# A change to a kernel

A Trainium2 kernel in Tile for eight cores. Each change is traced through the code before it is run; then its result is given, and at the end why.

## The inputs

From the reference program:

~~~python
kernel_name = 'mk_flamingo_gated_d2_seqx_r4_5016f5'
~~~

The reference program's inputs, by name, type and shape, before any split over the cores:

~~~text
x: bfloat16 [8, 256, 512]
ctx_2048: bfloat16 [8, 256, 512]
g_xattn: bfloat16 [2]
g_ffn: bfloat16 [2]
L0_xattn_Wh: bfloat16 [4, 128, 128]
L0_xattn_wg_w: bfloat16 [512, 512]
L0_xattn_wo_w: bfloat16 [512, 512]
L0_xattn_gn_gamma: bfloat16 [512]
L0_xattn_gn_beta: bfloat16 [512]
L0_ffn_W_up: bfloat16 [512, 512]
L0_ffn_W_down: bfloat16 [512, 512]
L0_ffn_W_gate: bfloat16 [8, 512]
L0_ffn_W_expert: bfloat16 [512, 512]
L1_ffn_w_gate: bfloat16 [512, 64]
L1_ffn_w_shared_up: bfloat16 [512, 256]
L1_ffn_w_shared_down: bfloat16 [128, 512]
L1_ffn_w_up: bfloat16 [64, 512, 128]
L1_ffn_w_down: bfloat16 [64, 64, 512]
~~~

## The kernel

This version passes the check below.

~~~python
from contextlib import ExitStack
import ml_dtypes
import numpy as np
import concourse.bass as bass
from concourse import mybir
BF = mybir.dt.bfloat16
HF = mybir.dt.float16
F32 = mybir.dt.float32
ALU = mybir.AluOpType
ACT = mybir.ActivationFunctionType
AX = mybir.AxisListType
NC8 = [list(range(8))]
D = 512
NE = 64
NPAIR = 33
GUARD_ENGINES = (mybir.EngineType.PE, mybir.EngineType.Activation, mybir.EngineType.DVE)
NWARM = 60
SC = float(1.0 / np.sqrt(32.0))
def input_shard_spec():
    return {"x": (None, ("core_a", "core_b", "hbm"), None)}
def _tables():
    S, H = 256, 4
    gam = 1.0 - 2.0 ** (-5.0 - np.arange(H, dtype=np.float64))
    idx = np.arange(S, dtype=np.float64)
    expo = idx[None, :] - idx[:, None]
    Dm = np.where(expo[None] <= 0, gam[:, None, None] ** expo[None], 0.0)
    Dn = Dm / np.sqrt(Dm.sum(-1))[:, None, :]
    Dn = Dn / np.sqrt(128.0)
    dn = np.zeros((8, 128, 256), np.float32)
    for c in range(8):
        dn[c] = Dn[:, 32 * c : 32 * c + 32, :].reshape(128, 256)
    pre = np.zeros((8, 4, 2, 8, 256), np.float32)
    b = np.arange(8)
    for c in range(8):
        for half in range(2):
            bp = 4 * half + np.arange(4)
            for R in range(8):
                m = (bp[:, None] < b[None, :]) | ((bp[:, None] == b[None, :]) & (R < c))
                pre[c, :, half, R, :] = np.repeat(m.astype(np.float32), 32, axis=1)
    p = np.arange(128)
    tri = ((p[:, None] < p[None, :]) & (p[:, None] // 32 == p[None, :] // 32)).astype(np.float32)
    bind = (p[:, None] // 32 == np.arange(4)[None, :]).astype(np.float32)
    return dn, pre, tri, bind
def kernel(tc, ins, outs):
    nc = tc.nc
    V, S, G, PE, SY = nc.vector, nc.scalar, nc.gpsimd, nc.tensor, nc.sync
    dn, pre, tri, bind = _tables()
    bf = ml_dtypes.bfloat16
    dn_d = nc.inline_tensor(dn, name="dn_tab")
    pre_d = nc.inline_tensor(pre.astype(bf), name="pre_tab")
    cst_d = nc.inline_tensor(np.concatenate([np.eye(128, dtype=np.float32), tri, bind], axis=1).astype(bf), name="cst_tab")
    idh_d = nc.inline_tensor(np.eye(128, dtype=np.float16), name="idh_tab")
    pid = nc.sync.partition_id()
    S.preload_act_table_set("exp_and_others")
    with ExitStack() as st:
        pool = st.enter_context(tc.sbuf_pool(name="sb", bufs=1))
        work = st.enter_context(tc.sbuf_pool(name="wk", bufs=2))
        ps = st.enter_context(tc.psum_pool(name="ps", bufs=2))
        psu = st.enter_context(tc.psum_pool(name="psu", bufs=4))
        acc = st.enter_context(tc.psum_pool(name="acc", bufs=1))
        dram = st.enter_context(tc.tile_pool(name="dr", bufs=1, space=bass.MemoryType.DRAM))
        stA = st.enter_context(ExitStack())
        pa_ = stA.enter_context(tc.sbuf_pool(name="sba", bufs=1))
        small = [False]
        nbank = [0]
        def bank(dt=F32, n=512, name="bk"):
            nbank[0] += 1
            if small[0] or nbank[0] % 3 == 0:
                return ps.tile([128, n], dt, name=name, tag="bk")
            return psu.tile([128, n], dt, name=name, tag="up")
        def big_bank(name):
            return psu.tile([128, 512], F32, name=name, tag="up")
        def evac2(out, in_, n):
            V.tensor_copy(out[:, 0 : n // 2], in_[:, 0 : n // 2])
            S.copy(out[:, n // 2 : n], in_[:, n // 2 : n])
        warm = pa_.tile([128, D], BF, name="warm")
        V.memset(warm[:], 0.0)
        def warm_up(n, cols=256):
            pw_ = acc.tile([128, D], F32, name="pwarm", tag="y1")
            for _ in range(n):
                PE.matmul(out=pw_[:, 0:cols], lhsT=warm[:, 0:128], rhs=warm[:, 0:cols], start=True, stop=True)
        cst = pool.tile([128, 260], BF, name="cst")
        idh = pool.tile([128, 128], HF, name="idh")
        xb = pa_.tile([128, 2, D], BF, name="xb")
        ctx = pa_.tile([128, 16, D], BF, name="ctx")
        wh = pa_.tile([128, 4, 128], BF, name="wh")
        wg = pa_.tile([128, 4, D], BF, name="wg")
        wo = pa_.tile([128, 4, D], BF, name="wo")
        wup = pa_.tile([128, 4, D], BF, name="wup")
        wdn = pa_.tile([128, 4, D], BF, name="wdn")
        wex = pa_.tile([128, 4, D], BF, name="wex")
        wgt = pa_.tile([8, D], BF, name="wgt")
        cown = pool.tile([128, 2, D], BF, name="cown")
        dnm = pa_.tile([128, 256], F32, name="dnm")
        prem = pool.tile([4, 2, 8, 256], BF, name="prem")
        gam = pa_.tile([128, D], BF, name="gam")
        bet = pa_.tile([128, D], BF, name="bet")
        gates = pool.tile([128, 4], BF, name="gates")
        wgate1 = pool.tile([128, 4, NE], BF, name="wgate1")
        wsu = pool.tile([128, 4, 256], BF, name="wsu")
        wup1 = pool.tile([128, NE, 4, 128], BF, name="wup1")
        def ktile(w):
            return w[:, :].rearrange("(k p) d -> p k d", p=128)
        def bcast(v, n):
            return v[:].rearrange("(o n) -> o n", o=1).to_broadcast([128, n])
        SY.dma_start(out=xb[:], in_=ins["x"][:, :, :].rearrange("b j d -> (b j) d").rearrange("(t p) d -> p t d", p=128))
        SY.dma_start(out=idh[:], in_=idh_d[:, :])
        SY.dma_start(out=cst[:], in_=cst_d[:, :])
        SY.dma_start(out=wh[:], in_=ins["L0_xattn_Wh"][:, :, :].rearrange("h d e -> d h e"))
        cf = ins["ctx_2048"][:, :, :].rearrange("b s d -> (b s) d").rearrange("(q p) d -> p q d", p=128)
        for i in range(4):
            SY.dma_start(out=ctx[:, 4 * i : 4 * i + 4, :], in_=cf[:, 4 * i : 4 * i + 4, :])
        SY.dma_start(out=dnm[:], in_=dn_d[bass.ds(pid, 1), :, :].rearrange("o p t -> (o p) t"))
        SY.dma_start(out=wg[:], in_=ktile(ins["L0_xattn_wg_w"]))
        SY.dma_start(out=gam[:], in_=bcast(ins["L0_xattn_gn_gamma"], D))
        SY.dma_start(out=bet[:], in_=bcast(ins["L0_xattn_gn_beta"], D))
        SY.dma_start(out=gates[:, 0:2], in_=bcast(ins["g_xattn"], 2))
        SY.dma_start(out=gates[:, 2:4], in_=bcast(ins["g_ffn"], 2))
        SY.dma_start(out=wo[:], in_=ktile(ins["L0_xattn_wo_w"]))
        SY.dma_start(out=wup[:], in_=ktile(ins["L0_ffn_W_up"]))
        SY.dma_start(out=wdn[:], in_=ktile(ins["L0_ffn_W_down"]))
        SY.dma_start(out=wex[:], in_=ktile(ins["L0_ffn_W_expert"]))
        SY.dma_start(out=wgt[:], in_=ins["L0_ffn_W_gate"][:, :])
        for T in range(2):
            SY.dma_start(out=cown[:, T, :], in_=ins["ctx_2048"][4 * T : 4 * T + 4, bass.ds(pid * 32, 32), :])
        SY.dma_start(out=wgate1[:], in_=ins["L1_ffn_w_gate"][:, :].rearrange("(p k) e -> p k e", k=4))
        SY.dma_start(out=prem[:], in_=pre_d[bass.ds(pid, 1), :, :, :, :].rearrange("o b h r t -> (o b) h r t"))
        SY.dma_start(out=wsu[:], in_=ins["L1_ffn_w_shared_up"][:, :].rearrange("(p k) e -> p k e", k=4))
        upv = ins["L1_ffn_w_up"][:, :, :].rearrange("e (p k) h -> p e k h", k=4)
        for i in range(8):
            SY.dma_start(out=wup1[:, 8 * i : 8 * i + 8, :, :], in_=upv[:, 8 * i : 8 * i + 8, :, :])
        ident = cst[:, 0:128]
        trim = cst[:, 128:256]
        bindm = cst[:, 256:260]
        nhalf = pool.tile([128, 2], F32, name="nhalf")
        G.memset(nhalf[:], -0.5)
        one4 = pool.tile([4, 1], BF, name="one4")
        G.memset(one4[:], 1.0)
        warm_up(14)
        def ln_stats(src, eps, name):
            st6 = work.tile([128, 6], F32, name=name + "s")
            mv = work.tile([128, 2], F32, name=name + "m")
            rs = work.tile([128, 1], F32, name=name + "r")
            V.bn_stats(out=st6[:], in_=src)
            V.bn_aggr(out=mv[:], in_=st6[:])
            V.tensor_scalar(out=rs[:], in0=mv[:, 1:2], scalar1=eps, scalar2=None, op0=ALU.add)
            G.tensor_tensor(out=rs[:], in0=rs[:], in1=nhalf[:, 0:1], op=ALU.pow)
            return mv, rs
        def layernorm(src, out, name):
            mv, rs = ln_stats(src, 1e-5, name)
            V.tensor_scalar(out=out, in0=src, scalar1=mv[:, 0:1], scalar2=rs[:], op0=ALU.subtract, op1=ALU.mult)
        def transpose_tile(src, dst, strided=False, name="ptt"):
            pt = bank(HF, 1024, name)
            for k in range(4):
                a = src[:, k::4] if strided else src[:, k * 128 : (k + 1) * 128]
                PE.transpose(out=pt[:, k * 128 : k * 128 + 128], in_=a, identity=idh[:])
            evac2(dst.rearrange("p k t -> p (k t)"), pt, 512)
        xf = pa_.tile([128, 2, D], F32, name="xf")
        xT1 = pa_.tile([128, 2, 4, 128], HF, name="xT1")
        for T in range(2):
            xn1 = work.tile([128, D], HF, name="xn")
            layernorm(xb[:, T, :], xn1[:], "l1")
            transpose_tile(xn1, xT1[:, T])
        G.tensor_copy(xf[:], xb[:])
        pw = bank(BF, 1024, "pw")
        whT = pa_.tile([128, 4, 128], BF, name="whT")
        for h in range(4):
            PE.transpose(out=pw[:, h * 128 : h * 128 + 128], in_=wh[:, h, :], identity=ident)
        evac2(whT[:].rearrange("p h e -> p (h e)"), pw, 512)
        pm = bank()
        mh = pa_.tile([128, 4, 128], BF, name="mh")
        for h in range(4):
            PE.matmul(out=pm[:, h * 128 : h * 128 + 128], lhsT=whT[:, h, :], rhs=whT[:, h, :], start=True, stop=True)
        evac2(mh[:].rearrange("p h e -> p (h e)"), pm, 512)
        qT = pa_.tile([128, 4, 256], BF, name="qT")
        for T in range(2):
            pq = bank()
            for h in range(4):
                PE.matmul(out=pq[:, h * 128 : h * 128 + 128], lhsT=mh[:, h, :], rhs=xT1[:, T, h, :], start=True, stop=True)
            V.tensor_copy(qT[:, 0:2, T * 128 : T * 128 + 128], pq[:, 0:256].rearrange("p (h t) -> p h t", h=2))
            S.copy(qT[:, 2:4, T * 128 : T * 128 + 128], pq[:, 256:512].rearrange("p (h t) -> p h t", h=2))
        ctxT = pa_.tile([128, 4, 8, 256], BF, name="ctxT")
        psc = acc.tile([128, 256], F32, name="psc", tag="y0")
        def scores(b):
            for h in range(4):
                PE.matmul(
                    out=psc[32 * h : 32 * h + 32, :], lhsT=qT[:, h, b * 32 : b * 32 + 32], rhs=ctxT[:, h, b, :],
                    start=b == 0, stop=b == 7, tile_position=(0, 32 * h),
                )
        for b in range(8):
            pt = bank(BF, 1024, "ptc")
            for h in range(4):
                for th in range(2):
                    PE.transpose(
                        out=pt[:, h * 256 + th * 128 : h * 256 + th * 128 + 128],
                        in_=ctx[:, 2 * b + th, h * 128 : h * 128 + 128], identity=ident,
                    )
            V.tensor_copy(ctxT[:, 0:2, b, :], pt[:, 0:512].rearrange("p (h t) -> p h t", h=2))
            S.copy(ctxT[:, 2:4, b, :], pt[:, 512:1024].rearrange("p (h t) -> p h t", h=2))
            if b:
                scores(b - 1)
        scores(7)
        am = pa_.tile([128, 256], F32, name="am")
        am1 = pa_.tile([128, 256], F32, name="am1")
        ab = pa_.tile([128, 256], BF, name="ab")
        V.tensor_tensor(out=am[:], in0=psc[:], in1=dnm[:], op=ALU.mult)
        V.tensor_scalar(out=am1[:], in0=am[:], scalar1=1.0, scalar2=None, op0=ALU.max)
        V.scalar_tensor_tensor(out=ab[:], in0=am[:], scalar=-1.0, in1=am1[:], op0=ALU.mult, op1=ALU.max)
        Wg_ = pa_.tile([128, 2, D], HF, name="Wg_")
        Wb_ = pa_.tile([128, 2, D], HF, name="Wb_")
        for T in range(2):
            pg = bank()
            for k in range(4):
                PE.matmul(out=pg[:], lhsT=xT1[:, T, k, :], rhs=wg[:, k, :], start=k == 0, stop=k == 3)
            wr = work.tile([128, D], HF, name="wr")
            S.activation(out=wr[:], in_=pg[:], func=ACT.Relu)
            V.tensor_tensor(out=Wg_[:, T, :], in0=wr[:], in1=gam[:], op=ALU.mult)
            V.tensor_tensor(out=Wb_[:, T, :], in0=wr[:], in1=bet[:], op=ALU.mult)
        pa = bank(BF, 1024, "pa")
        for th in range(2):
            PE.transpose(out=pa[:, th * 128 : th * 128 + 128], in_=ab[:, th * 128 : th * 128 + 128], identity=ident)
        aT = pa_.tile([128, 2, 128], BF, name="aT")
        evac2(aT[:].rearrange("p a b -> p (a b)"), pa, 256)
        oT = pa_.tile([128, 2, 4, 128], BF, name="oT")
        for T in range(2):
            po = bank()
            for h in range(4):
                for b in range(4):
                    for th in range(2):
                        PE.matmul(
                            out=po[:, h * 128 + b * 32 : h * 128 + b * 32 + 32],
                            lhsT=ctx[:, 2 * (4 * T + b) + th, h * 128 : h * 128 + 128], rhs=aT[:, th, h * 32 : h * 32 + 32],
                            start=th == 0, stop=th == 1,
                        )
            evac2(oT[:, T].rearrange("p h t -> p (h t)"), po, 512)
        wupT = pa_.tile([128, 4, D], BF, name="wupT")
        wdnT = pa_.tile([128, 4, D], BF, name="wdnT")
        for src, dst in ((wup, wupT), (wdn, wdnT)):
            for kk in range(2):
                pt = bank(BF, 1024, "ptw")
                for k2 in range(2):
                    for o in range(4):
                        PE.transpose(
                            out=pt[:, k2 * 512 + o * 128 : k2 * 512 + o * 128 + 128],
                            in_=src[:, o, (2 * kk + k2) * 128 : (2 * kk + k2) * 128 + 128], identity=ident,
                        )
                evac2(dst[:, 2 * kk : 2 * kk + 2, :].rearrange("p k o -> p (k o)"), pt, 1024)
        wgtT = pa_.tile([128, 4, 8], BF, name="wgtT")
        pt = bank(BF, 1024, "ptg")
        for k in range(4):
            PE.transpose(out=pt[:, k * 8 : k * 8 + 8], in_=wgt[:, k * 128 : k * 128 + 128], identity=ident[0:8, 0:8])
        S.copy(wgtT[:].rearrange("p k e -> p (k e)"), pt[:, 0:32])
        v1 = pool.tile([128, 4, 8, 33], BF, name="v1")
        G.memset(v1[:, :, :, 32:33], 1.0)
        pt = bank(BF, 1024, "ptv")
        for k in range(4):
            for T in range(2):
                PE.transpose(out=pt[:, k * 256 + T * 128 : k * 256 + T * 128 + 128], in_=cown[:, T, k * 128 : k * 128 + 128], identity=ident)
        for k in range(4):
            S.copy(v1[:, k, :, 0:32], pt[:, k * 256 : k * 256 + 256].rearrange("p (g c) -> p g c", g=8))
        kmax = pool.tile([4, 2], F32, name="kmax")
        for T in range(2):
            sq = work.tile([128, D], BF, name="sq")
            G.tensor_tensor(out=sq[:], in0=cown[:, T, :], in1=cown[:, T, :], op=ALU.mult)
            pn = bank()
            PE.matmul(out=pn[0:4, :], lhsT=bindm, rhs=sq[:], start=True, stop=True)
            V.reduce_max(out=kmax[:, T : T + 1], in_=pn[0:4, :], axis=AX.X)
        tg = pool.tile([128, 4], F32, name="tg")
        V.tensor_scalar(out=tg[:], in0=gates[:], scalar1=2.0, scalar2=80.0, op0=ALU.mult, op1=ALU.min)
        S.activation(out=tg[:], in_=tg[:], func=ACT.Exp)
        V.tensor_scalar(out=tg[:], in0=tg[:], scalar1=1.0, scalar2=None, op0=ALU.add)
        V.reciprocal(out=tg[:], in_=tg[:])
        V.tensor_scalar(out=tg[:], in0=tg[:], scalar1=-2.0, scalar2=1.0, op0=ALU.mult, op1=ALU.add)
        wyT = pa_.tile([128, 2, 4, 128], HF, name="wyT")
        x1 = pa_.tile([128, 2, D], F32, name="x1")
        pOs = []
        for T in range(2):
            pO = bank()
            pOs.append(pO)
            for h in range(4):
                PE.matmul(out=pO[:, h * 128 : h * 128 + 128], lhsT=oT[:, T, h, :], rhs=wh[:, h, :], start=True, stop=True)
        wys = []
        for T in range(2):
            mvo, rso = ln_stats(pOs[T][:], 1e-3, "lo")
            nmr = work.tile([128, 1], F32, name="nmr")
            V.scalar_tensor_tensor(out=nmr[:], in0=mvo[:, 0:1], scalar=-1.0, in1=rso[:], op0=ALU.mult, op1=ALU.mult)
            z = work.tile([128, D], HF, name="z")
            S.activation(out=z[:], in_=pOs[T][:], func=ACT.Identity, scale=rso[:], bias=nmr[:])
            wy = work.tile([128, D], HF, name="xn")
            V.tensor_tensor(out=z[:], in0=z[:], in1=Wg_[:, T, :], op=ALU.mult)
            V.tensor_tensor(out=wy[:], in0=z[:], in1=Wb_[:, T, :], op=ALU.add)
            wys.append(wy)
        for T in range(2):
            transpose_tile(wys[T], wyT[:, T])
        for T in range(2):
            p_ = bank()
            for k in range(4):
                PE.matmul(out=p_[:], lhsT=wyT[:, T, k, :], rhs=wo[:, k, :], start=k == 0, stop=k == 3)
            V.scalar_tensor_tensor(out=x1[:, T, :], in0=p_[:], scalar=tg[:, 0:1], in1=xf[:, T, :], op0=ALU.mult, op1=ALU.add)
        xT2 = pa_.tile([128, 2, 4, 128], HF, name="xT2")
        uT = pa_.tile([128, 2, 4, 128], HF, name="uT")
        x2 = pool.tile([128, 2, D], F32, name="x2")
        qb = pool.tile([128, 2, D], HF, name="qb")
        for T in range(2):
            xn2 = work.tile([128, D], HF, name="xn")
            layernorm(x1[:, T, :], xn2[:], "l2")
            transpose_tile(xn2, xT2[:, T])
        def ffn(T):
            pl = bank()
            for k in range(4):
                PE.matmul(out=pl[:, 0:8], lhsT=xT2[:, T, k, :], rhs=wgtT[:, k, :], start=k == 0, stop=k == 3)
            t8 = work.tile([128, 8], F32, name="t8")
            V.max(out=t8[:], in_=pl[:, 0:8])
            e2 = work.tile([128, 1], F32, name="e2")
            V.tensor_tensor(out=e2[:], in0=t8[:, 1:2], in1=t8[:, 0:1], op=ALU.subtract)
            S.activation(out=e2[:], in_=e2[:], func=ACT.Exp)
            r1 = work.tile([128, 1], F32, name="r1")
            V.tensor_scalar(out=r1[:], in0=e2[:], scalar1=1.0, scalar2=None, op0=ALU.add)
            V.reciprocal(out=r1[:], in_=r1[:])
            rw = work.tile([128, 1], F32, name="rw")
            V.scalar_tensor_tensor(out=rw[:], in0=e2[:], scalar=r1[:], in1=r1[:], op0=ALU.mult, op1=ALU.add)
            V.tensor_tensor(out=rw[:], in0=rw[:], in1=tg[:, 2:3], op=ALU.mult)
            pu = bank()
            for o in range(4):
                for k in range(4):
                    PE.matmul(out=pu[:, o * 128 : o * 128 + 128], lhsT=wupT[:, k, o * 128 : o * 128 + 128], rhs=xT2[:, T, k, :], start=k == 0, stop=k == 3)
            pe_ = bank()
            for k in range(4):
                PE.matmul(out=pe_[:], lhsT=xT2[:, T, k, :], rhs=wex[:, k, :], start=k == 0, stop=k == 3)
            ud = uT[:, T].rearrange("p k t -> p (k t)")
            V.tensor_scalar(out=ud[:, 0:256], in0=pu[:, 0:256], scalar1=0.0, scalar2=None, op0=ALU.max)
            S.activation(out=ud[:, 256:512], in_=pu[:, 256:512], func=ACT.Relu)
            V.scalar_tensor_tensor(out=x1[:, T, :], in0=pe_[:], scalar=rw[:], in1=x1[:, T, :], op0=ALU.mult, op1=ALU.add)
            pd = bank()
            for k in range(4):
                PE.matmul(out=pd[:], lhsT=uT[:, T, k, :], rhs=wdnT[:, k, :], start=k == 0, stop=k == 3)
            V.scalar_tensor_tensor(out=x2[:, T, :], in0=pd[:], scalar=tg[:, 2:3], in1=x1[:, T, :], op0=ALU.mult, op1=ALU.add)
            layernorm(x2[:, T, :], qb[:, T, :], "l3")
        ffn(0)
        ffn(1)
        warm_up(NWARM)
        small[0] = True
        stA.close()
        pb_ = st.enter_context(tc.sbuf_pool(name="sbb", bufs=1, reuse_waits="tile"))
        wdn1 = pb_.tile([128, NPAIR, D], BF, name="wdn1")
        SY.dma_start(out=wdn1[:, 32, :], in_=ins["L1_ffn_w_shared_down"][:, :])
        dnv = ins["L1_ffn_w_down"][:, :, :].rearrange("(j e2) h d -> (e2 h) j d", e2=2)
        for i in range(4):
            SY.dma_start(out=wdn1[:, 8 * i : 8 * i + 8, :], in_=dnv[:, 8 * i : 8 * i + 8, :])
        rT = pb_.tile([128, 2, 4, 128], HF, name="rT")
        x3 = pb_.tile([128, 2, D], F32, name="x3")
        xT4 = pb_.tile([128, 2, 4, 128], HF, name="xT4")
        every = [pb_.tile([4, 8, NE], BF, name="every%d" % T) for T in range(2)]
        gt = [pb_.tile([128, 32, 128], BF, name="gt%d" % T) for T in range(2)]
        hT = [pb_.tile([128, NPAIR, 128], BF, name="hT%d" % T) for T in range(2)]
        flags = pool.tile([1, 2], mybir.dt.int32, name="flags")
        def score_bound(T):
            sq = work.tile([128, D], BF, name="sq")
            V.tensor_tensor(out=sq[:], in0=qb[:, T, :], in1=qb[:, T, :], op=ALU.mult)
            pn = bank()
            PE.matmul(out=pn[0:4, :], lhsT=bindm, rhs=sq[:], start=True, stop=True)
            qm = work.tile([4, 2], F32, name="qm")
            V.reduce_max(out=qm[:, 0:1], in_=pn[0:4, :], axis=AX.X)
            pr_ = work.tile([4, 1], BF, name="prd")
            V.tensor_tensor(out=pr_[:], in0=qm[:, 0:1], in1=kmax[:, T : T + 1], op=ALU.mult)
            pf = bank()
            PE.matmul(out=pf[0:1, 0:1], lhsT=pr_[:], rhs=one4[:], start=True, stop=True)
            V.tensor_scalar(out=flags[:, T : T + 1], in0=pf[0:1, 0:1], scalar1=4900.0 * 32.0, scalar2=None, op0=ALU.is_gt)
        def normalise(T, pr):
            for i in range(2):
                prv = pr[i][:, 0:264].rearrange("p (m c) -> p m c", c=33)
                rc = work.tile([128, 8], F32, name="rc")
                V.reciprocal(out=rc[:], in_=prv[:, :, 32])
                V.tensor_tensor(
                    out=rT[:, T, 2 * i : 2 * i + 2, :].rearrange("p m (g c) -> p (m g) c", c=32), in0=prv[:, :, 0:32],
                    in1=rc[:].rearrange("p (m o) -> p m o", o=1).to_broadcast([128, 8, 32]), op=ALU.mult,
                )
        def pr_banks():
            return [acc.tile([128, 512], F32, name="pr%d" % i, tag="y%d" % i) for i in range(2)]
        def scoresT(T, g4, nt, nmb=None, pk=None):
            sl = slice(32 * g4, 32 * g4 + 32)
            if pk is None:
                pk = big_bank("pk")
            PE.matmul(out=pk[:], lhsT=cown[sl, T, nt * 128 : nt * 128 + 128], rhs=qb[sl, T, :], start=True, stop=nmb is None, tile_position=(32 * g4, 0))
            if nmb is not None:
                for mt in range(4):
                    PE.matmul(out=pk[:, mt * 128 : mt * 128 + 128], lhsT=nmb[:, mt, :], rhs=ident, start=False, stop=mt == 3)
            return pk
        def weighted(T, g4, pT, pr):
            for mt in range(4):
                o = (mt % 2) * 132 + g4 * 33
                for nt in range(4):
                    PE.matmul(out=pr[mt // 2][:, o : o + 33], lhsT=pT[:, nt, mt * 128 : mt * 128 + 128], rhs=v1[:, nt, 4 * T + g4, :], start=nt == 0, stop=nt == 3)
        def attend_true_max(T):
            pr = pr_banks()
            pq = bank()
            nmb = pb_.tile([128, 4, 128], BF, name="nmb", bufs=1)
            pT = pb_.tile([128, 4, D], BF, name="pTs", bufs=1)
            mx = work.tile([128, 1], F32, name="mx", bufs=1)
            for g4 in range(4):
                sl = slice(32 * g4, 32 * g4 + 32)
                for mt in range(4):
                    PE.matmul(out=pq[:], lhsT=qb[sl, T, mt * 128 : mt * 128 + 128], rhs=cown[sl, T, :], start=True, stop=True, tile_position=(32 * g4, 0))
                    V.reduce_max(out=mx[:], in_=pq[:], axis=AX.X)
                    V.tensor_scalar(out=mx[:], in0=mx[:], scalar1=-1.0, scalar2=None, op0=ALU.mult)
                    V.tensor_copy(nmb[:, mt, :], mx[:].to_broadcast([128, 128]))
                for nt in range(4):
                    pk = scoresT(T, g4, nt, nmb, pq)
                    S.activation(out=pT[:, nt, :], in_=pk[:], func=ACT.Exp, scale=SC)
                weighted(T, g4, pT, pr)
            normalise(T, pr)
        def guard(T):
            rv = nc.values_load(flags[0:1, T : T + 1], engines=GUARD_ENGINES, min_val=0, max_val=1)
            with tc.If(rv > 0):
                attend_true_max(T)
        class Attend:
            AHEAD = 4
            def __init__(self, T):
                self.T, self.pr, self.pk, self.pT, self.n, self.issued, self.ready = T, None, {}, None, 0, 0, []
            def issue(self, upto):
                while self.issued < min(upto, 16):
                    self.pk[self.issued] = scoresT(self.T, self.issued // 4, self.issued % 4)
                    self.issued += 1
            def weigh(self):
                if self.pr is None:
                    self.pr = pr_banks()
                for g4, pT in self.ready:
                    weighted(self.T, g4, pT, self.pr)
                self.ready = []
            def run(self, upto):
                while self.n < upto:
                    i = self.n
                    if i % 4 == 0:
                        self.pT = work.tile([128, 4, D], BF, name="pT")
                    self.issue(i + 1)
                    S.activation(out=self.pT[:, i % 4, :], in_=self.pk.pop(i)[:], func=ACT.Exp, scale=SC)
                    self.issue(i + 1 + self.AHEAD)
                    self.n += 1
                    if self.n % 4 == 0:
                        self.ready.append((i // 4, self.pT))
                    if self.pr is not None or upto == 16:
                        self.weigh()
                if upto == 16:
                    normalise(self.T, self.pr)
        def after_attention(T):
            pt = bank(HF, 1024, "ptr")
            for mt in range(4):
                PE.transpose(out=pt[:, mt * 128 : mt * 128 + 128], in_=rT[:, T, mt, :], identity=idh[:])
            V.scalar_tensor_tensor(out=x3[:, T, :], in0=pt[:, 0:512], scalar=tg[:, 1:2], in1=x2[:, T, :], op0=ALU.mult, op1=ALU.add)
            xn4 = work.tile([128, D], HF, name="xn")
            layernorm(x3[:, T, :], xn4[:], "l4")
            transpose_tile(xn4, xT4[:, T], strided=True)
        def routing(T):
            pl = bank()
            for k in range(4):
                PE.matmul(out=pl[:, 0:NE], lhsT=xT4[:, T, k, :], rhs=wgate1[:, k, :], start=k == 0, stop=k == 3)
            lgt = work.tile([128, NE], F32, name="lgt")
            V.tensor_copy(lgt[:], pl[:, 0:NE])
            m8 = work.tile([128, 8], F32, name="m8")
            sel = work.tile([128, NE], BF, name="sel")
            V.max(out=m8[:], in_=lgt[:])
            V.tensor_scalar(out=sel[:], in0=lgt[:], scalar1=m8[:, 5:6], scalar2=None, op0=ALU.is_ge)
            pc = bank()
            PE.matmul(out=pc[0:4, 0:NE], lhsT=bindm, rhs=sel[:], start=True, stop=True)
            cnt = work.tile([4, NE], BF, name="cnt")
            V.tensor_copy(cnt[:], pc[0:4, 0:NE])
            with tc.collective(replica_groups=NC8, shared_outs=[every[T][:]], sems=1) as cc:
                (recv,) = cc.sems
                cc.remote_dma_broadcast_einops(every[T][:], cnt[:], remote_sem=recv, repeat="R p f -> S p R f")
                cc.wait_inc(recv, 16, acquire=[every[T][:]])
            sg = work.tile([128, NE], F32, name="sg")
            if T == 0:
                S.activation(out=sg[:], in_=lgt[:], func=ACT.Exp, scale=-1.0)
                V.tensor_scalar(out=sg[:], in0=sg[:], scalar1=1.0, scalar2=None, op0=ALU.add)
                V.reciprocal(out=sg[:], in_=sg[:])
                V.tensor_tensor(out=sg[:], in0=sg[:], in1=sel[:], op=ALU.mult)
            else:
                S.activation(out=sg[:], in_=lgt[:], func=ACT.Tanh, scale=0.5)
                V.scalar_tensor_tensor(out=sg[:], in0=sg[:], scalar=1.0, in1=sel[:], op0=ALU.add, op1=ALU.mult)
            sw = work.tile([128, 1], F32, name="sw")
            V.reduce_sum(out=sw[:], in_=sg[:], axis=AX.X)
            V.reciprocal(out=sw[:], in_=sw[:])
            V.tensor_scalar(out=sg[:], in0=sg[:], scalar1=sw[:], scalar2=None, op0=ALU.mult)
            return sel, sg
        def routing_b(T, sel, sg):
            pp = bank()
            PE.matmul(out=pp[:, 0:NE], lhsT=trim, rhs=sel[:], start=True, stop=False)
            for half in range(T + 1):
                for R in range(8):
                    PE.matmul(
                        out=pp[:, 0:NE], lhsT=prem[:, half, R, T * 128 : T * 128 + 128], rhs=every[half][:, R, :],
                        start=False, stop=half == T and R == 7,
                    )
            wt = work.tile([128, NE], BF, name="wt")
            V.scalar_tensor_tensor(out=wt[:], in0=pp[:, 0:NE], scalar=256.0, in1=sg[:], op0=ALU.is_lt, op1=ALU.mult)
            pt = bank(BF, 1024, "ptw2")
            PE.transpose(out=pt[0:NE, 0:128], in_=wt[:], identity=ident)
            wT = work.tile([NE, 128], BF, name="wT")
            V.tensor_copy(wT[:], pt[0:NE, 0:128])
            wTd = dram.tile([NE, 128], BF, name="wTd%d" % T)
            SY.dma_start(out=wTd[:], in_=wT[:])
            wTv = wTd[:].rearrange("(j e2) t -> e2 j t", e2=2)
            for q in range(2):
                for e2_ in range(2):
                    SY.dma_start(
                        out=gt[T][64 * e2_ : 64 * e2_ + 64, 16 * q : 16 * q + 16, :],
                        in_=wTv[e2_ : e2_ + 1, 16 * q : 16 * q + 16, :].to_broadcast([64, 16, 128]),
                    )
        def gated(T, hs, g_, v_, lo, n):
            sgt = work.tile([128, 512], BF, name="sgt")
            S.activation(out=sgt[lo, 0:n], in_=g_, func=ACT.Silu)
            V.tensor_tensor(out=hs, in0=sgt[lo, 0:n], in1=v_, op=ALU.mult)
        def up_shared(T):
            pu = big_bank("pu")
            for half in range(2):
                for k in range(4):
                    PE.matmul(out=pu[:, half * 128 : half * 128 + 128], lhsT=wsu[:, k, 128 * half : 128 * half + 128], rhs=xT4[:, T, k, :], start=k == 0, stop=k == 3)
            gated(T, hT[T][:, 32, :], pu[:, 128:256], pu[:, 0:128], slice(0, 128), 128)
        def up_block(T, jj):
            hs = hT[T][:, 4 * jj : 4 * jj + 4, :].rearrange("p j t -> p (j t)")
            for par in range(2):
                lo = slice(64 * par, 64 * par + 64)
                pu = big_bank("pu")
                for a in range(4):
                    e = 2 * (4 * jj + a) + par
                    for k in range(4):
                        PE.matmul(out=pu[:, a * 128 : a * 128 + 128], lhsT=wup1[:, e, k, :], rhs=xT4[:, T, k, :], start=k == 0, stop=k == 3)
                gated(T, hs[lo, :], pu[0:64, :], pu[64:128, :], lo, 512)
        def gate_block(T, jj):
            hs = hT[T][:, 4 * jj : 4 * jj + 4, :].rearrange("p j t -> p (j t)")
            G.tensor_tensor(out=hs, in0=hs, in1=gt[T][:, 4 * jj : 4 * jj + 4, :].rearrange("p j t -> p (j t)"), op=ALU.mult)
        ov = outs[0][:, :, :].rearrange("(t b) (r j) d -> t b j r d", t=2, r=8)
        def moe_down(T, cuts):
            py = acc.tile([128, D], F32, name="py", tag="y%d" % T)
            order = [32] + list(range(32))
            for c0, c1 in cuts:
                for n_, j in enumerate(order):
                    PE.matmul(out=py[:, c0:c1], lhsT=hT[T][:, j, :], rhs=wdn1[:, j, c0:c1], start=n_ == 0, stop=n_ == 32)
                w_ = c1 - c0
                yo = pb_.tile([128, w_], BF, name="yo%d_%d" % (T, c0))
                fin = pb_.tile([128, 8, w_], BF, name="fin%d_%d" % (T, c0))
                V.scalar_tensor_tensor(out=yo[:], in0=py[:, c0:c1], scalar=tg[:, 3:4], in1=x3[:, T, c0:c1], op0=ALU.mult, op1=ALU.add)
                with tc.collective(replica_groups=NC8, shared_outs=[fin[:]], sems=1) as cc:
                    (recv,) = cc.sems
                    cc.remote_dma_broadcast_einops(fin[:], yo[:], remote_sem=recv, repeat="R p f -> S p R f")
                    cc.wait_inc(recv, 16, acquire=[fin[:]])
                for b in range(4):
                    (SY, S)[b % 2].dma_start(out=ov[T, b, :, :, c0:c1], in_=fin[32 * b : 32 * b + 32, :, :])
        a0, a1 = Attend(0), Attend(1)
        a0.run(8)
        score_bound(0)
        score_bound(1)
        a0.run(16)
        a1.run(4)
        guard(0)
        after_attention(0)
        a1.run(16)
        ra = [routing(0)]
        guard(1)
        after_attention(1)
        ra.append(routing(1))
        up_shared(0)
        for jj in range(8):
            up_block(0, jj)
            if jj == 2:
                routing_b(0, *ra[0])
            if jj == 5:
                routing_b(1, *ra[1])
            if jj >= 3:
                gate_block(0, jj - 3)
        for jj in range(5, 8):
            gate_block(0, jj)
        moe_down(0, [(0, D)])
        up_shared(1)
        for jj in range(8):
            up_block(1, jj)
            gate_block(1, jj)
        moe_down(1, [(0, D // 2), (D // 2, D)])
~~~

## The check

Each version is built for the chip and then run in the instruction-level simulator with its race detector on. The run must end, and the outputs must be finite and agree with the reference within bounds. A version can fail by a data race, a semaphore race, a deadlock, NaN or inf, wrong values, a read of memory that it has not written, or a refusal by the build. The simulator fills memory that was never written with NaN and refuses most reads of bytes that still belong to an earlier tile. Tile gives a tile its slot at its first write; tiles of one tag take their slots in the order in which the code first writes them, while other ready work may be reordered; a deadlock over slots is found when the kernel is built. The race detector takes semaphore waits and drains, with what follows from them, as order. Queue order serves between TensorE's matmuls and transposes, except in the row-tile case below; on another engine it does not order a compute instruction's write after an earlier compute instruction's read, whatever the distance. It also counts as data races, when nothing orders them, two engines on one PSUM bank and 32-partition quadrant, reads included; two matmuls from different row tiles of one tiling mode into one bank and quadrant; and two Pool instructions in which different Q7 cores both read or both write the same 16 partitions, the cores being counted from each operand's start partition. A wait on an engine's compute instruction covers its earlier compute instructions. Most reads of SBUF or PSUM bytes last written under another tensor's name are refused, padding included.

## Change 1, to the kernel above

~~~diff
--- before.py
+++ after.py
@@ -14,7 +14,6 @@
 NE = 64
 NPAIR = 33
 GUARD_ENGINES = (mybir.EngineType.PE, mybir.EngineType.Activation, mybir.EngineType.DVE)
-NWARM = 60
 SC = float(1.0 / np.sqrt(32.0))
 def input_shard_spec():
     return {"x": (None, ("core_a", "core_b", "hbm"), None)}
@@ -75,10 +74,12 @@
             S.copy(out[:, n // 2 : n], in_[:, n // 2 : n])
         warm = pa_.tile([128, D], BF, name="warm")
         V.memset(warm[:], 0.0)
-        def warm_up(n, cols=256):
-            pw_ = acc.tile([128, D], F32, name="pwarm", tag="y1")
+        def warm_up(n, src=None, out=None):
+            lhsT = warm[:, 0:128] if src is None else ident
+            src = warm[:] if src is None else src
+            out = acc.tile([128, D], F32, name="pwarm", tag="y1")[:] if out is None else out
             for _ in range(n):
-                PE.matmul(out=pw_[:, 0:cols], lhsT=warm[:, 0:128], rhs=warm[:, 0:cols], start=True, stop=True)
+                PE.matmul(out=out, lhsT=lhsT, rhs=src, start=True, stop=True)
         cst = pool.tile([128, 260], BF, name="cst")
         idh = pool.tile([128, 128], HF, name="idh")
         xb = pa_.tile([128, 2, D], BF, name="xb")
@@ -136,7 +137,7 @@
         G.memset(nhalf[:], -0.5)
         one4 = pool.tile([4, 1], BF, name="one4")
         G.memset(one4[:], 1.0)
-        warm_up(14)
+        warm_up(9)
         def ln_stats(src, eps, name):
             st6 = work.tile([128, 6], F32, name=name + "s")
             mv = work.tile([128, 2], F32, name=name + "m")
@@ -161,6 +162,7 @@
             xn1 = work.tile([128, D], HF, name="xn")
             layernorm(xb[:, T, :], xn1[:], "l1")
             transpose_tile(xn1, xT1[:, T])
+            warm_up(3, xT1[:, T].rearrange("p k t -> p (k t)"))
         G.tensor_copy(xf[:], xb[:])
         pw = bank(BF, 1024, "pw")
         whT = pa_.tile([128, 4, 128], BF, name="whT")
@@ -233,6 +235,20 @@
                             start=th == 0, stop=th == 1,
                         )
             evac2(oT[:, T].rearrange("p h t -> p (h t)"), po, 512)
+        tg = pool.tile([128, 4], F32, name="tg")
+        V.tensor_scalar(out=tg[:], in0=gates[:], scalar1=2.0, scalar2=80.0, op0=ALU.mult, op1=ALU.min)
+        S.activation(out=tg[:], in_=tg[:], func=ACT.Exp)
+        V.tensor_scalar(out=tg[:], in0=tg[:], scalar1=1.0, scalar2=None, op0=ALU.add)
+        V.reciprocal(out=tg[:], in_=tg[:])
+        V.tensor_scalar(out=tg[:], in0=tg[:], scalar1=-2.0, scalar2=1.0, op0=ALU.mult, op1=ALU.add)
+        wyT = pa_.tile([128, 2, 4, 128], HF, name="wyT")
+        x1 = pa_.tile([128, 2, D], F32, name="x1")
+        pOs = []
+        for T in range(2):
+            pO = bank()
+            pOs.append(pO)
+            for h in range(4):
+                PE.matmul(out=pO[:, h * 128 : h * 128 + 128], lhsT=oT[:, T, h, :], rhs=wh[:, h, :], start=True, stop=True)
         wupT = pa_.tile([128, 4, D], BF, name="wupT")
         wdnT = pa_.tile([128, 4, D], BF, name="wdnT")
         for src, dst in ((wup, wupT), (wdn, wdnT)):
@@ -258,27 +274,6 @@
                 PE.transpose(out=pt[:, k * 256 + T * 128 : k * 256 + T * 128 + 128], in_=cown[:, T, k * 128 : k * 128 + 128], identity=ident)
         for k in range(4):
             S.copy(v1[:, k, :, 0:32], pt[:, k * 256 : k * 256 + 256].rearrange("p (g c) -> p g c", g=8))
-        kmax = pool.tile([4, 2], F32, name="kmax")
-        for T in range(2):
-            sq = work.tile([128, D], BF, name="sq")
-            G.tensor_tensor(out=sq[:], in0=cown[:, T, :], in1=cown[:, T, :], op=ALU.mult)
-            pn = bank()
-            PE.matmul(out=pn[0:4, :], lhsT=bindm, rhs=sq[:], start=True, stop=True)
-            V.reduce_max(out=kmax[:, T : T + 1], in_=pn[0:4, :], axis=AX.X)
-        tg = pool.tile([128, 4], F32, name="tg")
-        V.tensor_scalar(out=tg[:], in0=gates[:], scalar1=2.0, scalar2=80.0, op0=ALU.mult, op1=ALU.min)
-        S.activation(out=tg[:], in_=tg[:], func=ACT.Exp)
-        V.tensor_scalar(out=tg[:], in0=tg[:], scalar1=1.0, scalar2=None, op0=ALU.add)
-        V.reciprocal(out=tg[:], in_=tg[:])
-        V.tensor_scalar(out=tg[:], in0=tg[:], scalar1=-2.0, scalar2=1.0, op0=ALU.mult, op1=ALU.add)
-        wyT = pa_.tile([128, 2, 4, 128], HF, name="wyT")
-        x1 = pa_.tile([128, 2, D], F32, name="x1")
-        pOs = []
-        for T in range(2):
-            pO = bank()
-            pOs.append(pO)
-            for h in range(4):
-                PE.matmul(out=pO[:, h * 128 : h * 128 + 128], lhsT=oT[:, T, h, :], rhs=wh[:, h, :], start=True, stop=True)
         wys = []
         for T in range(2):
             mvo, rso = ln_stats(pOs[T][:], 1e-3, "lo")
@@ -297,6 +292,7 @@
             for k in range(4):
                 PE.matmul(out=p_[:], lhsT=wyT[:, T, k, :], rhs=wo[:, k, :], start=k == 0, stop=k == 3)
             V.scalar_tensor_tensor(out=x1[:, T, :], in0=p_[:], scalar=tg[:, 0:1], in1=xf[:, T, :], op0=ALU.mult, op1=ALU.add)
+            warm_up(5, wyT[:, T].rearrange("p k t -> p (k t)"))
         xT2 = pa_.tile([128, 2, 4, 128], HF, name="xT2")
         uT = pa_.tile([128, 2, 4, 128], HF, name="uT")
         x2 = pool.tile([128, 2, D], F32, name="x2")
@@ -338,7 +334,13 @@
             layernorm(x2[:, T, :], qb[:, T, :], "l3")
         ffn(0)
         ffn(1)
-        warm_up(NWARM)
+        kmax = pool.tile([4, 2], F32, name="kmax")
+        for T in range(2):
+            sq = work.tile([128, D], BF, name="sq")
+            G.tensor_tensor(out=sq[:], in0=cown[:, T, :], in1=cown[:, T, :], op=ALU.mult)
+            pn = bank()
+            PE.matmul(out=pn[0:4, :], lhsT=bindm, rhs=sq[:], start=True, stop=True)
+            V.reduce_max(out=kmax[:, T : T + 1], in_=pn[0:4, :], axis=AX.X)
         small[0] = True
         stA.close()
         pb_ = st.enter_context(tc.sbuf_pool(name="sbb", bufs=1, reuse_waits="tile"))
@@ -381,6 +383,7 @@
             sl = slice(32 * g4, 32 * g4 + 32)
             if pk is None:
                 pk = big_bank("pk")
+                warm_up(1, qb[:, T, 0:192], pk[:, 0:192])
             PE.matmul(out=pk[:], lhsT=cown[sl, T, nt * 128 : nt * 128 + 128], rhs=qb[sl, T, :], start=True, stop=nmb is None, tile_position=(32 * g4, 0))
             if nmb is not None:
                 for mt in range(4):
~~~

### Trace

1. The hunks, in order.
 - `NWARM` goes.
 - `warm_up` gains `src` and `out`. By default it still takes an `acc` tile, tag "y1", now 512 columns wide.
 - The first call drops from 14 to 9.
 - Three warm matmuls follow each `xT1` transpose.
 - `tg`, `wyT`, `x1` and the two `pO` banks move ahead of the `ptw`, `ptg` and `ptv` transposes.
 - `kmax` (tag "sq", `pn` banks) moves behind `ffn(1)`, where `warm_up(NWARM)` goes.
 - Five warm matmuls follow each `wo` projection.
 - `scoresT` writes `pk[:, 0:192]` with one warm matmul before the real one.

2. Names. Does any use of `NWARM` or `cols` survive? The two call sites were `warm_up(14)` and `warm_up(NWARM)`; the first is rewritten and the second deleted. `ident` is read inside the helper only when `src` is given, and `ident = cst[:, 0:128]` precedes every call.

3. Shapes and dtypes.
 - Default call: lhsT [128,128] BF, rhs `warm[:]` [128,512], out [128,512] F32, exactly one 2 KiB bank.
 - `xT1[:, T]` and `wyT[:, T]` are [128,4,128] and contiguous, so `p (k t)` is [128,512] HF.
 - In `scoresT`, `qb[:, T, 0:192]` is [128,192] against `pk[:, 0:192]`.
 - BF stationary with HF moving already appears in `lhsT=mh[:, h, :], rhs=xT1[:, T, h, :]`. Output is F32 in PSUM, which is what TensorE may write. All legal.

4. Who wrote the operands?
 - `xT1[:, T]` is written in both halves by `evac2` inside `transpose_tile`, just before.
 - `wyT[:, T]` is filled by `transpose_tile(wys[T], wyT[:, T])` in the preceding loop.
 - `qb[:, T]` is written by `layernorm(x2[:, T, :], qb[:, T, :], "l3")` in `ffn`.
 - `cst` comes by DMA.
 - `warm` is in `pa_`, closed at `stA.close()`. Does the `scoresT` call touch it afterwards? With `src` given, both conditional expressions skip `warm`; `ident` and `qb` are in `pool`. No stale access there.

5. Tag "y1", one slot. First writes in code order: `pwarm` (9), `pwarm` for xT1 T=0 and T=1, `pwarm` for wo T=0 and T=1, then `pr1`. No `pwarm` is ever read, so each release depends only on its own PE matmuls, and the next tile's first write follows on the same engine. The wo warm matmuls wait for `wyT`, which needs nothing from "y1". `psc` is on "y0". No cycle exists.

6. The long-held `pO` banks. Counting `bank()` calls: ptt 1, 2; pw 3; pm 4; pq 5, 6; ptc 7 to 14; pg 15, 16; pa 17; po 18, 19; pO 20 (up) and 21 (bk, divisible by 3); ptw 22 up, 23 up, 24 bk, 25 up; ptg 26 up; ptv 27 bk. Live "up" slots: pO0 plus 22, 23, 25 make four, so 26 may need one to free. Can it stall for ever?
 - Tiles 22, 23 and 25 free after `evac2`, which only needs V and S.
 - If the slot handed to 26 were that of pO0, its release needs `ln_stats(pOs[0])` and the `z` activation. These read `pOs`, `rso` and `nmr`, and write "los", "lom", "lor", "nmr" and "z" with two buffers for two trips. None depends on ptg, ptv or any later bank, so that ready work can run ahead.
 - For "bk", 27 follows 21 and 24 and the same argument holds.
 - `wy` uses tag "xn", whose two `l1` tiles were consumed by the early transposes.
 The slots cannot deadlock.

7. Moved `tg`. Its reads are `gates` (DMA) only; its readers (`wo` combine, `ffn`, `after_attention`, `moe_down`) all come later. The block is the same instructions, and no wait was written by hand that could be lost.

8. Moved `kmax`. The reader is `kmax[:, T : T + 1]` in `score_bound`, still later. `pn` becomes banks 42 (bk) and 43 (up), taken before `small[0] = True` and emptied by `V.reduce_max`. `sq` has two buffers: the G writes come first, then the `score_bound` V writes reuse them after the PE reads, which Tile tracks. On Pool, `sq` operands start at partition 0 as does the `pow` on `rs`, so each core keeps its own 16 partitions. `cown` and `kmax` are in `pool`, untouched by `stA.close()`.

9. `scoresT` values. With `pk is None`, the warm matmul writes `pk[:, 0:192]` with start and stop, then the score matmul writes all 512 columns with `start=True, stop=nmb is None`. The Trainium skill's PSUM page says `first_mm` clears the bits of the bank over the written quadrants and overwrites, so the identity product leaves nothing in what the Exp reads. That product is finite anyway, being `qb` itself.

10. `scoresT` ordering. Are these two writes a conflict across row tiles? The warm matmul contracts over 128 rows, the whole array; the score matmul contracts over 32 rows at `tile_position=(32 * g4, 0)`. The counted race is two different row tiles of one tiling mode. Here the modes differ, full height against 32 rows, so queue order serves. The TensorE page of the Trainium skill also has MATMULs starting and completing in program order. `attend_true_max` mixes the same pair in one bank in reverse, but its branch may not run, so the mode distinction carries this step.

11. Two score matmuls of different g4 in one bank: for instance g4=0 item 3 and g4=1 item 4 are separate `pk` tiles. A slot comes round only after `S.activation` has read the old tile, and the new first writer, the warm matmul, inherits that wait. Warm matmul and score matmul share PE, so the Exp of the new tile waits for the score, the later one. No collision with ScalarE on that bank.

12. Depth. `issue(i + 1 + self.AHEAD)` keeps items i+1 to i+4 live in four "up" slots after item i's Exp is issued. The added matmul writes the same tile and takes no slot. `attend_true_max` passes `pq`, so no warm matmul occurs there.

13. Weighing. No step ends in a fault. The riskiest new access is the full-array write of `pk[:, 0:192]` straight before a row-tiled write to the same bank; it closes because the tiling modes differ and `start=True` over `pk[:]` overwrites it. Next is the held `pO` pair, closed by `ln_stats(pOs[T][:], ...)` needing no later bank. The forecast is that the version passes.

Verdict before the run: it passes the check (chance of passing: 86 in 100).

### Result

The version passed the check.

## Why change 1 passed

A near version deadlocked:

~~~text
concourse.bass_interp.DeadlockException: Deadlock detected!
Tile pT_1326 (needed by I-1327, InstActivation from kernel.py::438) is waiting for a slot of tag 'pT' (without tag= or offset=, a tile's tag is its name) of pool 'wk' (bufs=2); all of that tag's slots are held by pT_1275, pT_975.
Tile pk_1328 (needed by I-1329, InstMatmult from kernel.py::81) is waiting for a slot of tag 'up' of pool 'psu' (bufs=4); all of that tag's slots are held by pk_1277, pk_1299, pk_1303, pk_1307.
If the tiles on a line above must be live at the same time, raise bufs= for their tag or give some of them another tag.
[cut]
~~~

From that version to this one:

~~~diff
--- before.py
+++ after.py
@@ -76,8 +76,9 @@
         V.memset(warm[:], 0.0)
         def warm_up(n, src=None, out=None):
+            lhsT = warm[:, 0:128] if src is None else ident
             src = warm[:] if src is None else src
             out = acc.tile([128, D], F32, name="pwarm", tag="y1")[:] if out is None else out
             for _ in range(n):
-                PE.matmul(out=out, lhsT=warm[:, 0:128], rhs=src, start=True, stop=True)
+                PE.matmul(out=out, lhsT=lhsT, rhs=src, start=True, stop=True)
         cst = pool.tile([128, 260], BF, name="cst")
         idh = pool.tile([128, 128], HF, name="idh")
~~~

The place most easily broken is the added call in `scoresT`, `warm_up(1, qb[:, T, 0:192], pk[:, 0:192])`. It runs after `stA.close()`, and `warm` belongs to the closed pool `pa_`, whose space `pb_` reuses with `reuse_waits="tile"`. The line `lhsT = warm[:, 0:128] if src is None else ident` keeps `warm` out of it, since `ident` is in `pool`.

The near version read `warm` there. A tile's release depends on all its accessors, so `warm` stayed held until the last warm matmul that `scoresT` issues.

The ids fit `a1.run(16)`: `pT_975` is group 0, `pT_1275` group 1, `pT_1326` group 2, and `pk_1277`, `pk_1299`, `pk_1303`, `pk_1307` are items 8 to 11. I-1329 is the warm matmul of item 12. Likely loop, since the message is cut: a `pb_` tile over the bytes of `warm` waits for that matmul; `normalise(0)` or the guarded branch waits for the `pb_` tile; the new `pr` banks wait for the old ones; `weighted` cannot free `pT_975`; the Exps of items 8 to 11 lack a `pT`; item 12 gets no bank.

The deciding rule, release after every accessor, is Tile's; the message supplies the held slots. The deadlock gave no program.

The trace in hindsight. Step 4 decided it: "both conditional expressions skip `warm`; `ident` and `qb` are in `pool`." It asked only about a stale access, whereas the near run shows a deadlock from the held release.

Step 1 is false in "an `acc` tile, tag "y1", now 512 columns wide": the tile was `[128, D]`, 512 columns, before too; only the matmul's write grew from `cols=256`. The bank counts of steps 6 and 8 and the look-ahead of step 12 recount correctly.

The pass settles the doubts of steps 6 and 10: the held `pO` banks, when the kernel is built, and, for the simulator, the full-array write before a row-tiled one in the same bank. How the chip treats that last pair was not run.

To carry over. When a helper is called again after a pool has closed, check every tile its body still reads: a late read of a closed pool's tile holds that space, and whatever reuses it can wait in a cycle with the reader.
